# A change to a kernel

A Trainium2 kernel in raw Bass. Each change is traced through the code before it is run; then its result is given, and at the end why.

## The inputs

From the reference program:

~~~python
kernel_name = 'mk_cond_resid_d4_seqx_r4_03d825'
~~~

The reference program's inputs, by name, type and shape:

~~~text
x: float32 [64, 64, 512]
itok_B_1_198: int32 [64]
itok_B_0_7: int32 [64]
itok_B_0_6: int32 [64]
itok_B_0_3: int32 [64]
L0_cond_weights: float32 [200, 64, 64]
L1_cond_weights: float32 [8, 64, 64]
L2_cond_W: float32 [512, 512]
L2_cond_A: float32 [8, 16, 512]
L2_cond_Bm: float32 [8, 512, 16]
L2_cond_scalings: float32 [8]
L3_cond_W_base: float32 [512, 512]
L3_cond_Wt: float32 [512, 512]
L3_cond_A: float32 [4, 16, 512]
L3_cond_B_w: float32 [4, 512, 16]
L3_cond_Wp: float32 [512, 512]
L3_cond_scaling: float32 [4]
~~~

## The kernel

This version passes the check below.

~~~python
from contextlib import ExitStack
import concourse.bass as bass
from concourse import mybir
F32 = mybir.dt.float32
F32R = mybir.dt.float32r
I32 = mybir.dt.int32
ALU = mybir.AluOpType
ACT = mybir.ActivationFunctionType
ET = mybir.EngineType
NP = 32
KC = 4
NX = 4
NS = 4
NTA = 4
NV = 8
NM = 4
NY = 4
NO = 3
NU = 2
QB = 4
A3T, A2T, B2T, B3T, A2N = 0, 256, 768, 1280, 1536
WA_COLS = 2048
ID, MB, AM, SC2, SC3 = 0, 128, 130, 138, 139
CC_COLS = 140
def build(nc, xT, wa, cc, w2, wbt, wt, wpt, w0t, w1, ivec, ireg, out):
    vd = nc.dram_tensor("v_table", (384, 512), F32).ap()
    with ExitStack() as ctx:
        def sb(name, shape, dt=F32):
            return ctx.enter_context(nc.sbuf_tensor(name, shape, dt))
        X = sb("X", [128, NX, 2, KC, 128])
        XS = sb("XS", [128, NS, KC, 256], F32R)
        FH = sb("FH", [128, KC, 512], F32R)
        FL = sb("FL", [128, KC, 512], F32R)
        TA2 = sb("TA2", [128, 8, 8, 16], F32R)
        TA3 = sb("TA3", [128, 8, 4, 8, 16], F32R)
        TAP = sb("TAP", [128, NTA, 8, 64], F32R)
        VP = sb("VP", [128, NV, 512], F32R)
        G3S = VP[:, :, :].rearrange("p (k h) n -> p k h n", h=2)
        W0G = sb("W0G", [128, 2 * QB, 64])
        BD0 = sb("BD0", [128, 2 * QB, 128])
        BD1 = sb("BD1", [128, 2 * QB, 128])
        W1I = sb("W1I", [128, 8, 64])
        MS = sb("MS", [128, NM, 2, 128], F32R)
        YS = sb("YS", [128, NY, 2, 512], F32R)
        W2S = YS
        OUT = sb("OUT", [128, NO, 2, 512])
        WPT = OUT[:, 0:2, :, :].rearrange("p a b n -> p (a b) n")
        B2S = sb("B2S", [128, KC, 2, 128], F32R)
        CU = sb("CU", [128, NU, 256])
        DU = sb("DU", [128, NU, 256])
        UU = sb("UU", [128, NU, 128])
        US = sb("US", [128, NU, 2, 128], F32R)
        WA = sb("WA", [128, WA_COLS])
        CC = sb("CC", [128, CC_COLS])
        W2 = sb("W2", [128, KC, 512])
        G3 = sb("G3", [128, KC, 512])
        WT = sb("WT", [128, KC, 512])
        W1R = sb("W1R", [128, 8, 64])
        PT = sb("PT", [128, KC, 64])
        BASE = sb("BASE", [128, KC, 64])
        AMS = sb("AMS", [128, 8])
        BDM = W1R[:, :, :].rearrange("p a n -> p (a n)")
        BDS = sb("BDS", [128, 2, 512], F32R)
        A2S = sb("A2S", [128, 2, 512], F32R)
        B3S = sb("B3S", [128, KC, 2, 64], F32R)
        WPS = YS
        T3 = sb("T3", [128, 2, 512])
        V2S = sb("V2S", [128, 2, 512], F32R)
        V3S = sb("V3S", [64, 2, 512], F32R)
        IV = sb("IV", [128, 66], I32)
        IX = sb("IX", [128, 64], I32)
        IR = sb("IR", [1, 192], I32)
        bank = {n: ctx.enter_context(nc.psum_tensor(n, [128, 512], F32))
                for n in ("Y0", "Y1", "Y2", "Z0", "Z1", "U0", "U1", "M")}
        PTB, BASEB, BPB = bank["U0"], bank["U0"], bank["M"]
        V3B, V2B = bank["U1"], bank["Y2"]
        A3B = [bank[n] for n in ("M", "Z1", "U1", "Z0")]
        FB = [bank[n] for n in ("Y0", "Y1", "Z0", "Z1")]
        def sem(name):
            return ctx.enter_context(nc.semaphore(name))
        done = {e: sem(f"s_{e}") for e in ("pe", "act", "dve", "pool")}
        place = {e: {} for e in done}
        steps = {e: [] for e in done}
        s_in = {n: sem(f"s_{n}") for n in ("ix", "cc", "wa", "wt", "wpt", "w1")}
        s_w2 = [sem(f"s_w2{k}") for k in range(KC)]
        s_wbt = [sem(f"s_wbt{k}") for k in range(KC)]
        s_x = [sem(f"s_x{i}") for i in range(NX)]
        s_o = [sem(f"s_o{i}") for i in range(NO)]
        s_v = [sem(f"s_v{i}") for i in range(NV)]
        s_g = [sem(f"s_g{i}") for i in range(2)]
        s_vt = sem("s_vt")
        def step(e, name, fn):
            steps[e].append(fn)
            place[e][name] = len(steps[e])
        def after(eng, e, *name):
            eng.wait_ge(done[e], place[e][name])
        def prod(eng, o, pairs):
            for n, (l, r) in enumerate(pairs):
                last = eng.matmul(o, l, r, start=(n == 0), stop=(n == len(pairs) - 1))
            return last
        def twice(ap, n=64):
            return ap.rearrange("p (o n) -> p o n", o=1).broadcast_to([128, 2, n])
        def wa_k(at, n, k):
            return WA[:, at + n * k:at + n * (k + 1)]
        def pe_f(k, l, r):
            def f(eng):
                if (l, r) == (0, 0):
                    after(eng, "act", "w2h", k)
                    after(eng, "dve" if k == 0 else "act", "g3h", k)
                elif r:
                    after(eng, "dve" if k == 0 else "pool", "g3l", k)
                else:
                    after(eng, "pool" if k == 0 else "dve", "w2l", k)
                for c in range(KC):
                    t = slice(128 * c, 128 * c + 128)
                    last = eng.matmul(FB[c][:, :], W2S[:, k, l, t], G3S[:, k, r, :],
                                      start=(k == 0 and l + r == 0), stop=(k == KC - 1 and r == 1))
                return last
            return f
        def pe_v2(eng):
            after(eng, "dve", "b2l")
            return prod(eng, V2B[:, :], [(B2S[:, k, l, :], G3S[:, k, r, :])
                                         for k in range(KC) for l, r in ((0, 0), (0, 1), (1, 0))])
        def pe_pt(eng):
            eng.wait_ge(s_in["wt"], 16)
            for c in range(KC):
                last = prod(eng, PTB[:, 128 * c:128 * c + 128],
                            [(WT[:, k, 128 * c:128 * c + 128], twice(wa_k(A3T, 64, k))) for k in range(KC)])
            return last
        def pe_v3(eng):
            after(eng, "dve", "b3l")
            after(eng, "dve", "wpl")
            return prod(eng, V3B[:, :], [(B3S[:, k, :, :].rearrange("p h n -> p (h n)"), WPS[:, k, r, :])
                                         for k in range(KC) for r in range(2)])
        def pe_bp(eng):
            after(eng, "act", "pt")
            return prod(eng, BPB[:, 0:128], [(wa_k(B2T, 128, k), twice(PT[:, k, :])) for k in range(KC)])
        def pe_base(eng):
            for c in range(KC):
                last = prod(eng, BASEB[:, 128 * c:128 * c + 128],
                            [(W2[:, k, 128 * c:128 * c + 128], twice(PT[:, k, :])) for k in range(KC)])
            return last
        def pe_a3(k):
            def f(eng):
                after(eng, "dve", "a2nl")
                after(eng, "dve", "bdl")
                if k == 1:
                    after(eng, "dve", "fl", 3)
                if k == 2:
                    after(eng, "dve", "v3d")
                if k == 3:
                    after(eng, "dve", "fl", 2)
                t = slice(128 * k, 128 * k + 128)
                return prod(eng, A3B[k][:, :], [(A2S[:, l, t], BDS[:, r, :]) for l, r in ((0, 0), (0, 1), (1, 0))])
            return f
        def pe_m(i):
            def f(eng):
                after(eng, "pool", "bd", i // QB)
                if i == 0:
                    after(eng, "dve", "t3", 0)
                else:
                    after(eng, "dve", "ml", i - 1)
                s = i % (2 * QB)
                return eng.matmul(bank["M"][:, 0:128], BD0[:, s, :], BD1[:, s, :], start=True, stop=True)
            return f
        def pe_lr1(i):
            def f(eng):
                after(eng, "dve", "xl", i)
                after(eng, "dve", "tap", i)
                if i == 0:
                    after(eng, "act", "base")
                elif i == 1:
                    after(eng, "dve", "t3", 2)
                else:
                    after(eng, "dve", "du", i - 2)
                return prod(eng, bank[f"U{i % 2}"][:, 0:256],
                            [(TAP[:, i % NTA, 2 * k:2 * k + 2, :].rearrange("p h n -> p (h n)"),
                              XS[:, i % NS, k, :]) for k in range(KC)])
            return f
        def pe_main(i):
            def f(eng):
                after(eng, "dve", "xl", i)
                if i < 3:
                    after(eng, "dve", "fl", 3)
                    after(eng, "dve", "v2l")
                else:
                    after(eng, "dve", "yl", i - 3)
                o, s = bank[f"Y{i % 3}"][:, :], i % NS
                for k in range(KC):
                    hi, lo = XS[:, s, k, 0:128], XS[:, s, k, 128:256]
                    eng.matmul(o, hi, FH[:, k, :], start=(k == 0), stop=False)
                    eng.matmul(o, hi, FL[:, k, :], start=False, stop=False)
                    last = eng.matmul(o, lo, FH[:, k, :], start=False, stop=False)
                return last
            return f
        def pe_lr2(i):
            def f(eng):
                o = bank[f"Y{i % 3}"][:, :]
                after(eng, "dve", "ul", i)
                eng.wait_ge(s_v[i % NV], 16 * (i // NV + 1))
                eng.matmul(o, US[:, i % NU, 0, :], VP[:, i % NV, :], start=False, stop=False)
                return eng.matmul(o, US[:, i % NU, 1, :], VP[:, i % NV, :], start=False, stop=True)
            return f
        def pe_left(i):
            def f(eng):
                after(eng, "dve", "yl", i)
                after(eng, "dve", "ml", i)
                if i < 2:
                    after(eng, "dve", "t3", 3)
                if i >= 2:
                    after(eng, "act", "out", i - 2)
                m, y = MS[:, i % NM, :, :], YS[:, i % NY, :, :]
                return prod(eng, bank[f"Z{i % 2}"][:, :],
                            [(m[:, 0, :], y[:, 0, :]), (m[:, 0, :], y[:, 1, :]), (m[:, 1, :], y[:, 0, :])])
            return f
        def act_copy(out_, in_, *waits):
            def f(eng):
                for w in waits:
                    w(eng)
                return eng.activation(out_, in_, ACT.Copy)
            return f
        def w_step(e, *name):
            return lambda eng: after(eng, e, *name)
        def w_sem(s, v):
            return lambda eng: eng.wait_ge(s, v)
        def act_vh(dst, src, scale, *waits):
            def f(eng):
                for w in waits:
                    w(eng)
                return eng.activation(dst, src, ACT.Copy, scale=scale)
            return f
        def act_xh(i):
            def f(eng):
                g = i // 2
                eng.wait_ge(s_x[g % NX], 16 * (g // NX + 1))
                if i >= NS:
                    after(eng, "pe", "main", i - NS)
                    after(eng, "pe", "lr1", i - NS)
                return eng.activation(XS[:, i % NS, :, 0:128], X[:, g % NX, i % 2, :, :], ACT.Copy)
            return f
        def act_cu(i):
            def f(eng):
                after(eng, "pe", "lr1", i)
                if i >= NU:
                    after(eng, "dve", "du", i - NU)
                u = bank[f"U{i % 2}"]
                eng.activation(CU[0:64, i % NU, :], u[64:128, 0:256], ACT.Copy)
                return eng.activation(CU[64:128, i % NU, :], u[0:64, 0:256], ACT.Copy)
            return f
        def act_uh(i):
            def f(eng):
                after(eng, "dve", "uu", i)
                if i >= NU:
                    after(eng, "pe", "lr2", i - NU)
                for b in range(2):
                    c = slice(64 * b, 64 * b + 64)
                    last = eng.activation(US[:, i % NU, 0, c], UU[:, i % NU, c], ACT.Copy,
                                          scale=CC[:, MB + b:MB + b + 1])
                return last
            return f
        def act_mh(i):
            def f(eng):
                after(eng, "pe", "m", i)
                if i >= NM:
                    after(eng, "pe", "left", i - NM)
                return eng.activation(MS[:, i % NM, 0, :], bank["M"][:, 0:128], ACT.Copy)
            return f
        def act_yh(i):
            def f(eng):
                after(eng, "pe", "lr2", i)
                if i >= NY:
                    after(eng, "pe", "left", i - NY)
                return eng.activation(YS[:, i % NY, 0, :], bank[f"Y{i % 3}"][:, :], ACT.Copy)
            return f
        def act_out(i):
            def f(eng):
                g = i // 2
                after(eng, "pe", "left", i)
                if g >= NO:
                    eng.wait_ge(s_o[g % NO], 16 * (g // NO))
                return eng.activation(OUT[:, g % NO, i % 2, :], bank[f"Z{i % 2}"][:, :], ACT.Copy)
            return f
        def f32(ap):
            return ap.bitcast(F32)
        def minus(dst, src, high, *waits):
            def f(eng):
                for w in waits:
                    w(eng)
                return eng.tensor_tensor(dst, src, f32(high), ALU.subtract)
            return f
        def plus_identity(t, s, k):
            def f(eng):
                eng.wait_ge(s_in["cc"], 16)
                eng.wait_ge(s, 16)
                d = t[:, k, 128 * k:128 * k + 128]
                return eng.tensor_tensor(d, d, CC[:, ID:ID + 128], ALU.add)
            return f
        def dve_idx(eng):
            eng.wait_ge(s_in["ix"], 32)
            eng.tensor_scalar(IX[:, 0:32], IV[:, 0:32], 64.0, None, ALU.mult)
            return eng.tensor_scalar(IX[:, 32:64], IV[:, 32:64], 16.0, None, ALU.mult)
        def dve_idx2(eng):
            after(eng, "dve", "idx")
            for j in range(2):
                t = IX[:, 32 * j:32 * j + 32]
                last = eng.tensor_tensor(t, t, IV[:, 64 + j:65 + j].broadcast_to([128, 32]), ALU.add)
            return last
        def dve_w1(eng):
            eng.wait_ge(s_in["w1"], 32)
            eng.wait_ge(s_in["cc"], 16)
            for h in range(2):
                p = slice(64 * h, 64 * h + 64)
                last = eng.tensor_tensor(W1I[p, :, :], W1R[p, :, :],
                                         CC[p, 64 * h:64 * h + 64].rearrange("p (o n) -> p o n", o=1)
                                         .broadcast_to([64, 8, 64]), ALU.add)
            return last
        def dve_ams(eng):
            eng.wait_ge(s_in["cc"], 16)
            return eng.tensor_scalar(AMS[:, :], CC[:, AM:AM + 8], CC[:, SC2:SC2 + 1], None, ALU.mult)
        def dve_bdm(eng):
            after(eng, "pe", "bp")
            after(eng, "dve", "ams")
            return eng.tensor_tensor(BDM[:, :].rearrange("p (a n) -> p a n", a=8),
                                     BPB[:, 0:64].rearrange("p (o n) -> p o n", o=1).broadcast_to([128, 8, 64]),
                                     AMS[:, :].rearrange("p (a o) -> p a o", o=1).broadcast_to([128, 8, 64]),
                                     ALU.mult)
        def ta3(k, h):
            return TA3[:, :, :, 2 * k + h, :].rearrange("p a e r -> p (a e) r")
        def dve_t3(k):
            def f(eng):
                after(eng, "pe", "a3", k)
                after(eng, "act", "base")
                if k >= 2:
                    after(eng, "dve", "a3l", k - 2)
                    after(eng, "act", "a3h", k - 2)
                return eng.tensor_tensor(T3[:, k % 2, :].rearrange("p (a n) -> p a n", a=8),
                                         A3B[k][:, :].rearrange("p (a n) -> p a n", a=8),
                                         BASE[:, k:k + 1, :].broadcast_to([128, 8, 64]), ALU.add)
            return f
        def dve_vl(dst, src, scale, high, *waits):
            def f(eng):
                for w in waits:
                    w(eng)
                return eng.scalar_tensor_tensor(out=dst, in0=src, scalar=scale, in1=f32(high),
                                                op0=ALU.mult, op1=ALU.subtract)
            return f
        def dve_xl(i):
            def f(eng):
                after(eng, "act", "xh", i)
                return eng.tensor_tensor(XS[:, i % NS, :, 128:256], X[:, (i // 2) % NX, i % 2, :, :],
                                         f32(XS[:, i % NS, :, 0:128]), ALU.subtract)
            return f
        def dve_tap(i, sel):
            def f(eng):
                if i >= NTA:
                    after(eng, "pe", "lr1", i - NTA)
                if i == 0:
                    after(eng, "dve", "a3l", 3)
                    after(eng, "dve", "a2l")
                for b in range(2):
                    a, e = sel[2 * i + b]
                    c = 32 * b
                    eng.tensor_copy(TAP[:, i % NTA, :, c:c + 16],
                                    TA2[:, bass.DynSlice(a, 1), :, :].rearrange("p o k r -> p (o k) r"))
                    last = eng.tensor_copy(TAP[:, i % NTA, :, c + 16:c + 32],
                                           TA3[:, bass.DynSlice(a, 1), bass.DynSlice(e, 1), :, :]
                                           .rearrange("p o q k r -> p (o q k) r"))
                return last
            return f
        def dve_du(i):
            def f(eng):
                after(eng, "act", "cu", i)
                if i >= NU:
                    after(eng, "dve", "uu", i - NU)
                return eng.tensor_tensor(DU[:, i % NU, :], bank[f"U{i % 2}"][:, 0:256], CU[:, i % NU, :], ALU.add)
            return f
        def dve_uu(i):
            def f(eng):
                after(eng, "dve", "du", i)
                if i >= NU:
                    after(eng, "act", "uh", i - NU)
                    after(eng, "dve", "ul", i - NU)
                d = DU[:, i % NU, :]
                return eng.tensor_tensor(UU[:, i % NU, :], d[:, 0:128], d[:, 128:256], ALU.add)
            return f
        def dve_ul(i):
            def f(eng):
                after(eng, "act", "uh", i)
                for b in range(2):
                    c = slice(64 * b, 64 * b + 64)
                    last = eng.scalar_tensor_tensor(out=US[:, i % NU, 1, c], in0=UU[:, i % NU, c],
                                                    scalar=CC[:, MB + b:MB + b + 1],
                                                    in1=f32(US[:, i % NU, 0, c]), op0=ALU.mult, op1=ALU.subtract)
                return last
            return f
        def dve_ml(i):
            return minus(MS[:, i % NM, 1, :], bank["M"][:, 0:128], MS[:, i % NM, 0, :],
                         w_step("act", "mh", i))
        def dve_yl(i):
            return minus(YS[:, i % NY, 1, :], bank[f"Y{i % 3}"][:, :], YS[:, i % NY, 0, :],
                         w_step("act", "yh", i))
        def pool_zero(eng):
            eng.memset(BD0[:, :, :], 0.0)
            return eng.memset(BD1[:, :, :], 0.0)
        def pool_g3l(k):
            if k == 0:
                return minus(W2S[:, 0, 1, :], W2[:, 0, :], W2S[:, 0, 0, :], w_step("act", "w2h", 0))
            return minus(G3S[:, k, 1, :], G3[:, k, :], G3S[:, k, 0, :], w_step("act", "g3h", k))
        def pool_w0(q, least=0, most=QB):
            def f(eng):
                if q == 0:
                    after(eng, "dve", "idx2")
                if q >= 2:
                    after(eng, "pool", "bd", q - 2)
                for j in range(least, most):
                    i = QB * q + j
                    eng.indirect_dma_start(out=W0G[:, i % (2 * QB), :], out_offset=None, in_=w0t,
                                           in_offset=bass.IndirectOffsetOnAxis(ap=IX[:, i:i + 1], axis=0)
                                           ).then_inc(s_g[q % 2], 16)
            return f
        def pool_v(i):
            def f(eng):
                after(eng, "pool", "bd", i // QB)
                if i == 0:
                    eng.wait_ge(s_vt, 64)
                if i >= NV:
                    after(eng, "pe", "lr2", i - NV)
                eng.indirect_dma_start(out=f32(VP[:, i % NV, :]), out_offset=None, in_=vd,
                                       in_offset=bass.IndirectOffsetOnAxis(ap=IX[:, 32 + i:33 + i], axis=0)
                                       ).then_inc(s_v[i % NV], 16)
            return f
        def pool_bd(q, sel):
            def f(eng):
                if q == 0:
                    after(eng, "pool", "g3l", KC - 1)
                    after(eng, "dve", "w1i")
                    eng.wait_ge(s_in["cc"], 16)
                if q >= 2:
                    after(eng, "pe", "m", QB * (q - 1) - 1)
                for g in range(q, min(q + 2, NP // QB)):
                    eng.wait_ge(s_g[g % 2], 16 * QB * (g // 2 + 1))
                for i in range(max(QB * (q - 1), 0), QB * q):
                    eng.wait_ge(s_v[i % NV], 16 * (i // NV + 1))
                for j in range(QB):
                    i = QB * q + j
                    for b in range(2):
                        p, c = slice(64 * b, 64 * b + 64), slice(64 * b, 64 * b + 64)
                        eng.tensor_copy(BD1[p, i % (2 * QB), c],
                                        W1I[p, bass.DynSlice(sel[2 * i + b], 1), :].rearrange("p o n -> p (o n)"))
                r = slice(QB * (q % 2), QB * (q % 2) + QB)
                for b in range(2):
                    p, c = slice(64 * b, 64 * b + 64), slice(64 * b, 64 * b + 64)
                    last = eng.tensor_tensor(BD0[p, r, c], W0G[p, r, :],
                                             CC[p, 64 * b:64 * b + 64].rearrange("p (o n) -> p o n", o=1)
                                             .broadcast_to([64, QB, 64]), ALU.add)
                return last
            return f
        for k in range(KC):
            for l, r in ((0, 0), (0, 1), (1, 0)) if k == 0 else ((0, 0), (1, 0), (0, 1)):
                step("pe", ("f", k, l, r), pe_f(k, l, r))
        step("pe", ("v2",), pe_v2)
        step("pe", ("pt",), pe_pt)
        step("pe", ("v3",), pe_v3)
        step("pe", ("bp",), pe_bp)
        step("pe", ("base",), pe_base)
        for k in range(KC):
            step("pe", ("a3", k), pe_a3(k))
        step("pe", ("main", 0), pe_main(0))
        step("pe", ("m", 0), pe_m(0))
        step("pe", ("main", 1), pe_main(1))
        step("pe", ("lr1", 0), pe_lr1(0))
        step("pe", ("lr1", 1), pe_lr1(1))
        step("pe", ("m", 1), pe_m(1))
        step("pe", ("main", 2), pe_main(2))
        step("pe", ("lr2", 0), pe_lr2(0))
        step("pe", ("lr1", 2), pe_lr1(2))
        step("pe", ("m", 2), pe_m(2))
        step("pe", ("lr2", 1), pe_lr2(1))
        step("pe", ("lr1", 3), pe_lr1(3))
        step("pe", ("m", 3), pe_m(3))
        step("pe", ("left", 0), pe_left(0))
        for i in range(3, NP):
            step("pe", ("main", i), pe_main(i))
            step("pe", ("lr2", i - 1), pe_lr2(i - 1))
            if i + 1 < NP:
                step("pe", ("lr1", i + 1), pe_lr1(i + 1))
                step("pe", ("m", i + 1), pe_m(i + 1))
            step("pe", ("left", i - 2), pe_left(i - 2))
        step("pe", ("lr2", NP - 1), pe_lr2(NP - 1))
        step("pe", ("left", NP - 2), pe_left(NP - 2))
        step("pe", ("left", NP - 1), pe_left(NP - 1))
        sc2, sc3 = CC[:, SC2:SC2 + 1], CC[0:64, SC3:SC3 + 1]
        a2v = WA[:, A2T:A2T + 512].rearrange("p (k a r) -> p k a r", k=KC, a=8)
        def act_a2h(eng):
            eng.wait_ge(s_in["wa"], 16)
            for k in range(KC):
                last = eng.activation(TA2[:, :, 2 * k, :], a2v[:, k, :, :], ACT.Copy)
            return last
        def dve_a2l(eng):
            after(eng, "act", "a2h")
            for k in range(KC):
                last = eng.tensor_tensor(TA2[:, :, 2 * k + 1, :], a2v[:, k, :, :], f32(TA2[:, :, 2 * k, :]),
                                         ALU.subtract)
            return last
        b2v = WA[:, B2T:B2T + 512].rearrange("p (k n) -> p k n", k=KC)
        b3v = WA[:, B3T:B3T + 256].rearrange("p (k n) -> p k n", k=KC)
        a2n = WA[:, A2N:A2N + 512]
        last_f = ("pe", "f", KC - 1, 0, 1)
        step("act", ("w2h", 0), act_copy(W2S[:, 0, 0, :], W2[:, 0, :], w_step("dve", "g2", 0)))
        for k in range(1, KC):
            step("act", ("w2h", k), act_copy(W2S[:, k, 0, :], W2[:, k, :], w_step("dve", "g2", k)))
            step("act", ("g3h", k), act_copy(G3S[:, k, 0, :], G3[:, k, :], w_step("dve", "g3", k)))
        step("act", ("b2h",), act_copy(B2S[:, :, 0, :], b2v, w_sem(s_in["wa"], 16)))
        step("act", ("b3h",), act_copy(B3S[:, :, 0, :], b3v, w_sem(s_in["wa"], 16)))
        step("act", ("a2h",), act_a2h)
        step("act", ("a2nh",), act_copy(A2S[:, 0, :], a2n))
        step("act", ("xh", 0), act_xh(0))
        for c in range(KC):
            step("act", ("fh", c), act_copy(FH[:, c, :], FB[c][:, :], w_step(*last_f)))
        step("act", ("v2h",), act_vh(V2S[:, 0, :], V2B[:, :], sc2, w_step("pe", "v2"), w_sem(s_in["cc"], 16)))
        step("act", ("wph",), act_copy(WPS[:, :, 0, :], WPT[:, :, :], w_sem(s_in["wpt"], 16)))
        step("act", ("pt",), act_copy(PT[:, :, :], PTB[:, :].rearrange("p (k n) -> p k n", k=KC)[:, :, 0:64],
                                      w_step("pe", "pt")))
        step("act", ("xh", 1), act_xh(1))
        step("act", ("v3c",), act_copy(T3[0:64, 0, :], V3B[64:128, :], w_step("pe", "v3")))
        step("act", ("v3h",), act_vh(V3S[:, 0, :], T3[0:64, 1, :], sc3, w_step("dve", "v3d")))
        step("act", ("bdh",), act_copy(BDS[:, 0, :], BDM[:, :], w_step("dve", "bdm")))
        step("act", ("xh", 2), act_xh(2))
        step("act", ("base",), act_copy(BASE[:, :, :], BASEB[:, :].rearrange("p (k n) -> p k n", k=KC)[:, :, 0:64],
                                        w_step("pe", "base")))
        for k in range(KC):
            step("act", ("a3h", k), act_copy(ta3(k, 0), T3[:, k % 2, :].rearrange("p (c r) -> p c r", r=16),
                                             w_step("dve", "t3", k)))
        for i in range(NP + 3):
            if i < NP:
                step("act", ("cu", i), act_cu(i))
            if i >= 3:
                step("act", ("out", i - 3), act_out(i - 3))
            if i < NP:
                step("act", ("uh", i), act_uh(i))
                step("act", ("mh", i), act_mh(i))
            if i + 3 < NP:
                step("act", ("xh", i + 3), act_xh(i + 3))
            if 1 <= i <= NP:
                step("act", ("yh", i - 1), act_yh(i - 1))
        def g3h0(eng):
            after(eng, "dve", "g3", 0)
            return eng.tensor_copy(G3S[:, 0, 0, :], G3[:, 0, :])
        def v3d(eng):
            after(eng, "act", "v3c")
            return eng.tensor_tensor(T3[0:64, 1, :], V3B[0:64, :], T3[0:64, 0, :], ALU.add)
        for k in range(KC):
            step("dve", ("g2", k), plus_identity(W2, s_w2[k], k))
            step("dve", ("g3", k), plus_identity(G3, s_wbt[k], k))
            if k == 0:
                step("dve", ("g3h", 0), g3h0)
                step("dve", ("g3l", 0), minus(G3S[:, 0, 1, :], G3[:, 0, :], G3S[:, 0, 0, :], w_step("dve", "g3h", 0)))
            else:
                step("dve", ("w2l", k), minus(W2S[:, k, 1, :], W2[:, k, :], W2S[:, k, 0, :], w_step("act", "w2h", k)))
            if k == 1:
                step("dve", ("idx",), dve_idx)
                step("dve", ("idx2",), dve_idx2)
        step("dve", ("b2l",), minus(B2S[:, :, 1, :], b2v, B2S[:, :, 0, :], w_step("act", "b2h")))
        step("dve", ("b3l",), minus(B3S[:, :, 1, :], b3v, B3S[:, :, 0, :], w_step("act", "b3h")))
        step("dve", ("ams",), dve_ams)
        step("dve", ("w1i",), dve_w1)
        step("dve", ("xl", 0), dve_xl(0))
        for c in range(KC):
            step("dve", ("fl", c), minus(FL[:, c, :], FB[c][:, :], FH[:, c, :], w_step("act", "fh", c)))
        step("dve", ("v2l",), dve_vl(V2S[:, 1, :], V2B[:, :], sc2, V2S[:, 0, :], w_step("act", "v2h")))
        step("dve", ("wpl",), minus(WPS[:, :, 1, :], WPT[:, :, :], WPS[:, :, 0, :], w_step("act", "wph")))
        step("dve", ("a2nl",), minus(A2S[:, 1, :], a2n, A2S[:, 0, :], w_step("act", "a2nh")))
        step("dve", ("xl", 1), dve_xl(1))
        step("dve", ("v3d",), v3d)
        step("dve", ("v3l",), dve_vl(V3S[:, 1, :], T3[0:64, 1, :], sc3, V3S[:, 0, :], w_step("act", "v3h")))
        step("dve", ("bdm",), dve_bdm)
        step("dve", ("bdl",), minus(BDS[:, 1, :], BDM[:, :], BDS[:, 0, :], w_step("act", "bdh")))
        step("dve", ("a2l",), dve_a2l)
        step("dve", ("xl", 2), dve_xl(2))
        step("dve", ("t3", 0), dve_t3(0))
        step("dve", ("t3", 1), dve_t3(1))
        for k in range(KC):
            step("dve", ("a3l", k), minus(ta3(k, 1), T3[:, k % 2, :].rearrange("p (c r) -> p c r", r=16),
                                          ta3(k, 0), w_step("act", "a3h", k)))
            if k + 2 < KC:
                step("dve", ("t3", k + 2), dve_t3(k + 2))
        selp, seld = {}, {}
        def loads(eng_t, off, count, most):
            return nc.values_load_multi_w_load_instructions(
                IR[0:1, off:off + count], engines=[eng_t], min_val=0, max_val=most,
                skip_runtime_bounds_check_because="rows of the adapter tables, by the reference")[1]
        def load_ae(g):
            def f(eng):
                a = loads(ET.DVE, 64 + 16 * g, 16, 7)
                e = loads(ET.DVE, 128 + 16 * g, 16, 3)
                for b in range(16):
                    seld[16 * g + b] = (a[b], e[b])
            return f
        pre = {("dve", ("ams",)): load_ae(0)}
        for i in range(2):
            step("dve", ("tap", i), dve_tap(i, seld))
        for i in range(NP + 1):
            if i < NP:
                step("dve", ("du", i), dve_du(i))
                step("dve", ("uu", i), dve_uu(i))
                step("dve", ("ul", i), dve_ul(i))
            if i + 2 < NP:
                if (i + 2) % 8 == 0:
                    pre[("dve", ("tap", i + 2))] = load_ae((i + 2) // 8)
                step("dve", ("tap", i + 2), dve_tap(i + 2, seld))
            if i < NP:
                step("dve", ("ml", i), dve_ml(i))
            if i + 3 < NP:
                step("dve", ("xl", i + 3), dve_xl(i + 3))
            if i >= 1:
                step("dve", ("yl", i - 1), dve_yl(i - 1))
        def load_w1(g):
            def f(eng):
                for b, v in enumerate(loads(ET.Pool, 32 * g, 32, 7)):
                    selp[32 * g + b] = v
            return f
        pool = [(("zero",), pool_zero), (("w2l", 0), pool_g3l(0)), (None, pool_w0(0, 0, 1)),
                (("g3l", 1), pool_g3l(1)), (None, pool_w0(0, 1, 2)), (("g3l", 2), pool_g3l(2)),
                (None, pool_w0(0, 2, 3)), (("g3l", 3), pool_g3l(3)), (None, pool_w0(0, 3, 4)),
                (None, pool_w0(1)), (("bd", 0), pool_bd(0, selp))]
        NQ = NP // QB
        for q in range(NQ):
            pool += [(None, pool_v(QB * q + j)) for j in range(QB)]
            if q + 2 < NQ:
                pool.append((None, pool_w0(q + 2)))
            if q + 1 < NQ:
                pool.append((("bd", q + 1), pool_bd(q + 1, selp)))
        n = 0
        for name, _ in pool:
            if name is not None:
                n += 1
                place["pool"][name] = n
        def run(e, eng):
            names = {v: k for k, v in place[e].items()}
            for n, fn in enumerate(steps[e]):
                first = pre.get((e, names[n + 1]))
                if first:
                    first(eng)
                fn(eng).then_inc(done[e], 1)
        block = ctx.enter_context(nc.Block())
        @block.sync
        def _(eng):
            for k in range(KC):
                eng.dma_start(W2[:, k, :], w2[:, k, :]).then_inc(s_w2[k], 16)
                eng.dma_start(G3[:, k, :], wbt[:, k, :]).then_inc(s_wbt[k], 16)
                if k == 0:
                    eng.dma_start(CC[:, :], cc).then_inc(s_in["cc"], 16)
                if k == 1:
                    eng.dma_start(IV[:, :], ivec).then_inc(s_in["ix"], 16)
                    eng.dma_start(IR[:, :], ireg).then_inc(s_in["ix"], 16)
            eng.dma_start(WA[:, :], wa).then_inc(s_in["wa"], 16)
            for h in range(2):
                eng.dma_start(W1R[64 * h:64 * h + 64, :, :], w1).then_inc(s_in["w1"], 16)
            eng.dma_start(WT[:, :, :], wt).then_inc(s_in["wt"], 16)
            def load_x(g):
                if g >= NX:
                    after(eng, "dve", "xl", 2 * (g - NX) + 1)
                eng.dma_start(X[:, g % NX, :, :, :], xT[g]).then_inc(s_x[g % NX], 16)
            def store(g):
                after(eng, "act", "out", 2 * g + 1)
                eng.dma_start(out[256 * g:256 * g + 256, :].rearrange("(j p) n -> p j n", p=128),
                              OUT[:, g % NO, :, :]).then_inc(s_o[g % NO], 16)
            load_x(0)
            eng.dma_start(WPT[:, :, :], wpt).then_inc(s_in["wpt"], 16)
            load_x(1)
            after(eng, "dve", "v2l")
            for h in range(2):
                eng.dma_start(vd[192 * h:192 * h + 128, :], f32(V2S[:, h, :])).then_inc(s_vt, 16)
            after(eng, "dve", "v3l")
            for h in range(2):
                eng.dma_start(vd[192 * h + 128:192 * h + 192, :], f32(V3S[:, h, :])).then_inc(s_vt, 16)
            for g in range(2, NX):
                load_x(g)
            for g in range(NP // 2):
                if g + NX < NP // 2:
                    load_x(g + NX)
                store(g)
            for s in range(NO):
                eng.wait_ge(s_o[s], 16 * len(range(s, NP // 2, NO)))
        @block.tensor
        def _(eng):
            run("pe", eng)
        @block.scalar
        def _(eng):
            run("act", eng)
        @block.vector
        def _(eng):
            run("dve", eng)
        @block.gpsimd
        def _(eng):
            for name, fn in pool:
                if name is not None and name[0] == "bd" and name[1] % 4 == 0:
                    eng.wait_ge(s_in["ix"], 32)
                    load_w1(name[1] // 4)(eng)
                last = fn(eng)
                if name is not None:
                    last.then_inc(done["pool"], 1)
def kernel(x, itok_B_1_198, itok_B_0_7, itok_B_0_6, itok_B_0_3, L0_cond_weights, L1_cond_weights,
           L2_cond_W, L2_cond_A, L2_cond_Bm, L2_cond_scalings, L3_cond_W_base, L3_cond_Wt, L3_cond_A,
           L3_cond_B_w, L3_cond_Wp, L3_cond_scaling):
    import numpy as np
    import concourse.bacc as bacc
    from concourse.bass_utils import run_bass_kernel_spmd
    f = lambda a: np.asarray(a)
    x = f(x)
    i0, i1, ia, ie = (f(a) for a in (itok_B_1_198, itok_B_0_7, itok_B_0_6, itok_B_0_3))
    def chunks(m):
        n = m.shape[1]
        return m.reshape(4, 128, n).transpose(1, 0, 2).reshape(128, 4 * n)
    a2, b2, a3, b3 = f(L2_cond_A), f(L2_cond_Bm), f(L3_cond_A), f(L3_cond_B_w)
    wa = np.concatenate([
        chunks(a3.transpose(2, 0, 1).reshape(512, 64)),
        chunks(a2.transpose(2, 0, 1).reshape(512, 128)),
        chunks(b2.transpose(1, 0, 2).reshape(512, 128)),
        chunks(b3.transpose(1, 0, 2).reshape(512, 64)),
        a2.reshape(128, 512)], axis=1)
    p = np.arange(128)
    masks = ((p // 32) % 2)[:, None] == np.arange(2)[None, :]
    am = (p // 16)[:, None] == np.arange(8)[None, :]
    sc2 = np.repeat(f(L2_cond_scalings), 16)[:, None]
    sc3 = np.concatenate([np.repeat(f(L3_cond_scaling), 16)] * 2)[:, None]
    cc = np.concatenate([np.eye(128, dtype=np.float32), masks.astype(np.float32), am.astype(np.float32),
                         sc2, sc3], axis=1)
    xT = x.reshape(4096, 512).T.reshape(4, 128, 16, 2, 128).transpose(2, 1, 3, 0, 4)
    layer = (p // 16) % 2
    icon = np.stack([p % 64, (p // 64) * 192 + layer * 128 + p % 16], axis=1).astype(np.int32)
    ivec = np.concatenate([
        np.repeat(i0.reshape(32, 2).T, 64, axis=0),
        np.stack([np.repeat(np.stack([ia.reshape(32, 2).T, ie.reshape(32, 2).T], axis=1), 16, axis=1)] * 2)
        .reshape(128, 32),
        icon], axis=1)
    ireg = np.concatenate([i1, ia, ie])[None, :]
    arrays = {
        "xT": xT, "wa": wa, "cc": cc,
        "w2": chunks(f(L2_cond_W)), "wbt": chunks(f(L3_cond_W_base).T),
        "wt": chunks(f(L3_cond_Wt)), "wpt": chunks(f(L3_cond_Wp).T),
        "w0t": f(L0_cond_weights).transpose(0, 2, 1).reshape(12800, 64),
        "w1": f(L1_cond_weights).transpose(1, 0, 2),
        "ivec": ivec, "ireg": ireg,
    }
    arrays = {n: np.ascontiguousarray(a) for n, a in arrays.items()}
    nc = bacc.Bacc("TRN2", target_bir_lowering=False, num_devices=1)
    ap = {n: nc.dram_tensor(n, a.shape, mybir.dt.from_np(a.dtype), kind="ExternalInput").ap()
          for n, a in arrays.items()}
    out = nc.dram_tensor("out", (64, 64, 512), F32, kind="ExternalOutput").ap()
    for n in ("w2", "wbt", "wt", "wpt"):
        ap[n] = ap[n].rearrange("p (k n) -> p k n", k=4)
    build(nc, **ap, out=out.rearrange("b c t -> (b c) t"))
    r = run_bass_kernel_spmd(nc, [arrays], core_ids=[0])
    return r.results[0]["out"]
~~~

## The check

Each version is built for the chip and then run in the instruction-level simulator with its race detector on. The run must end, and the outputs must be finite and agree with the reference within bounds. A version can fail by a data race, a semaphore race, a deadlock, NaN or inf, wrong values, a read of memory that it has not written, or a refusal by the build. The simulator fills memory that was never written with NaN and refuses most reads of bytes that still belong to an earlier tile.

## Change 1, to the kernel above

~~~diff
--- before.py
+++ after.py
@@ -75,6 +75,7 @@
         PTB, BASEB, BPB = bank["U0"], bank["U0"], bank["M"]
         V3B, V2B = bank["U1"], bank["Y2"]
         A3B = [bank[n] for n in ("M", "Z1", "U1", "Z0")]
+        MB2 = [bank["M"][:, 256 * j:256 * j + 128] for j in range(2)]
         FB = [bank[n] for n in ("Y0", "Y1", "Z0", "Z1")]
         def sem(name):
             return ctx.enter_context(nc.semaphore(name))
@@ -129,9 +130,12 @@
             return last
         def pe_v3(eng):
             after(eng, "dve", "b3l")
-            after(eng, "dve", "wpl")
-            return prod(eng, V3B[:, :], [(B3S[:, k, :, :].rearrange("p h n -> p (h n)"), WPS[:, k, r, :])
-                                         for k in range(KC) for r in range(2)])
+            for k in range(KC):
+                after(eng, "dve", "wpl", k)
+                for r in range(2):
+                    last = eng.matmul(V3B[:, :], B3S[:, k, :, :].rearrange("p h n -> p (h n)"), WPS[:, k, r, :],
+                                      start=(k + r == 0), stop=(k + r == KC))
+            return last
         def pe_bp(eng):
             after(eng, "act", "pt")
             return prod(eng, BPB[:, 0:128], [(wa_k(B2T, 128, k), twice(PT[:, k, :])) for k in range(KC)])
@@ -158,10 +162,10 @@
                 after(eng, "pool", "bd", i // QB)
                 if i == 0:
                     after(eng, "dve", "t3", 0)
-                else:
-                    after(eng, "dve", "ml", i - 1)
+                if i >= 2:
+                    after(eng, "dve", "ml", i - 2)
                 s = i % (2 * QB)
-                return eng.matmul(bank["M"][:, 0:128], BD0[:, s, :], BD1[:, s, :], start=True, stop=True)
+                return eng.matmul(MB2[i % 2], BD0[:, s, :], BD1[:, s, :], start=True, stop=True)
             return f
         def pe_lr1(i):
             def f(eng):
@@ -263,7 +267,7 @@
                 after(eng, "pe", "m", i)
                 if i >= NM:
                     after(eng, "pe", "left", i - NM)
-                return eng.activation(MS[:, i % NM, 0, :], bank["M"][:, 0:128], ACT.Copy)
+                return eng.activation(MS[:, i % NM, 0, :], MB2[i % 2], ACT.Copy)
             return f
         def act_yh(i):
             def f(eng):
@@ -330,6 +334,8 @@
             def f(eng):
                 after(eng, "pe", "a3", k)
                 after(eng, "act", "base")
+                if k < 2:
+                    after(eng, "dve", "v3l")
                 if k >= 2:
                     after(eng, "dve", "a3l", k - 2)
                     after(eng, "act", "a3h", k - 2)
@@ -394,7 +400,7 @@
                 return last
             return f
         def dve_ml(i):
-            return minus(MS[:, i % NM, 1, :], bank["M"][:, 0:128], MS[:, i % NM, 0, :],
+            return minus(MS[:, i % NM, 1, :], MB2[i % 2], MS[:, i % NM, 0, :],
                          w_step("act", "mh", i))
         def dve_yl(i):
             return minus(YS[:, i % NY, 1, :], bank[f"Y{i % 3}"][:, :], YS[:, i % NY, 0, :],
@@ -517,14 +523,15 @@
         step("act", ("xh", 0), act_xh(0))
         for c in range(KC):
             step("act", ("fh", c), act_copy(FH[:, c, :], FB[c][:, :], w_step(*last_f)))
+        for k in range(KC):
+            step("act", ("wph", k), act_copy(WPS[:, k, 0, :], WPT[:, k, :], w_sem(s_in["wpt"], 16)))
         step("act", ("v2h",), act_vh(V2S[:, 0, :], V2B[:, :], sc2, w_step("pe", "v2"), w_sem(s_in["cc"], 16)))
-        step("act", ("wph",), act_copy(WPS[:, :, 0, :], WPT[:, :, :], w_sem(s_in["wpt"], 16)))
         step("act", ("pt",), act_copy(PT[:, :, :], PTB[:, :].rearrange("p (k n) -> p k n", k=KC)[:, :, 0:64],
                                       w_step("pe", "pt")))
         step("act", ("xh", 1), act_xh(1))
         step("act", ("v3c",), act_copy(T3[0:64, 0, :], V3B[64:128, :], w_step("pe", "v3")))
+        step("act", ("bdh",), act_copy(BDS[:, 0, :], BDM[:, :], w_step("dve", "bdm")))
         step("act", ("v3h",), act_vh(V3S[:, 0, :], T3[0:64, 1, :], sc3, w_step("dve", "v3d")))
-        step("act", ("bdh",), act_copy(BDS[:, 0, :], BDM[:, :], w_step("dve", "bdm")))
         step("act", ("xh", 2), act_xh(2))
         step("act", ("base",), act_copy(BASE[:, :, :], BASEB[:, :].rearrange("p (k n) -> p k n", k=KC)[:, :, 0:64],
                                         w_step("pe", "base")))
@@ -537,8 +544,8 @@
             if i >= 3:
                 step("act", ("out", i - 3), act_out(i - 3))
             if i < NP:
+                step("act", ("mh", i), act_mh(i))
                 step("act", ("uh", i), act_uh(i))
-                step("act", ("mh", i), act_mh(i))
             if i + 3 < NP:
                 step("act", ("xh", i + 3), act_xh(i + 3))
             if 1 <= i <= NP:
@@ -567,14 +574,15 @@
         step("dve", ("xl", 0), dve_xl(0))
         for c in range(KC):
             step("dve", ("fl", c), minus(FL[:, c, :], FB[c][:, :], FH[:, c, :], w_step("act", "fh", c)))
+        for k in range(KC):
+            step("dve", ("wpl", k), minus(WPS[:, k, 1, :], WPT[:, k, :], WPS[:, k, 0, :], w_step("act", "wph", k)))
         step("dve", ("v2l",), dve_vl(V2S[:, 1, :], V2B[:, :], sc2, V2S[:, 0, :], w_step("act", "v2h")))
-        step("dve", ("wpl",), minus(WPS[:, :, 1, :], WPT[:, :, :], WPS[:, :, 0, :], w_step("act", "wph")))
         step("dve", ("a2nl",), minus(A2S[:, 1, :], a2n, A2S[:, 0, :], w_step("act", "a2nh")))
         step("dve", ("xl", 1), dve_xl(1))
         step("dve", ("v3d",), v3d)
-        step("dve", ("v3l",), dve_vl(V3S[:, 1, :], T3[0:64, 1, :], sc3, V3S[:, 0, :], w_step("act", "v3h")))
         step("dve", ("bdm",), dve_bdm)
         step("dve", ("bdl",), minus(BDS[:, 1, :], BDM[:, :], BDS[:, 0, :], w_step("act", "bdh")))
+        step("dve", ("v3l",), dve_vl(V3S[:, 1, :], T3[0:64, 1, :], sc3, V3S[:, 0, :], w_step("act", "v3h")))
         step("dve", ("a2l",), dve_a2l)
         step("dve", ("xl", 2), dve_xl(2))
         step("dve", ("t3", 0), dve_t3(0))
@@ -603,13 +611,12 @@
             if i < NP:
                 step("dve", ("du", i), dve_du(i))
                 step("dve", ("uu", i), dve_uu(i))
+                step("dve", ("ml", i), dve_ml(i))
                 step("dve", ("ul", i), dve_ul(i))
             if i + 2 < NP:
                 if (i + 2) % 8 == 0:
                     pre[("dve", ("tap", i + 2))] = load_ae((i + 2) // 8)
                 step("dve", ("tap", i + 2), dve_tap(i + 2, seld))
-            if i < NP:
-                step("dve", ("ml", i), dve_ml(i))
             if i + 3 < NP:
                 step("dve", ("xl", i + 3), dve_xl(i + 3))
             if i >= 1:
~~~

### Trace

1. The hunks in order:
- New `MB2`: bank M columns 0:128 and 256:384.
- `pe_v3`: waits on `wpl` per k, with an explicit start/stop.
- `pe_m`: waits on `ml` i-2 instead of i-1 and writes `MB2[i % 2]`.
- `act_mh` and `dve_ml` read `MB2[i % 2]`.
- `dve_t3`: a wait on `v3l` for k<2.
- ACT order: `wph` split into four, ahead of `v2h`; `bdh` before `v3h`; `mh` before `uh`.
- DVE order: `wpl` split into four, ahead of `v2l`; `v3l` after `bdl`; `ml` before `ul`.

2. `MB2` addresses. A bank is [128, 512] F32, 2048 bytes per partition. Half 0 is bytes 0 to 511 and half 1 is bytes 1024 to 1535. Both lie in the single tensor "M", so in one bank, on all 128 partitions. Shapes of the matmul output and its readers remain [128,128] fp32.

3. `pe_v3` flags. k+r is 0 only at (0,0), so start is set once. k+r equals 4 only at (3,1), since r is at most 1 and k at most 3; stop lands on the last matmul. The steps `("wpl", k)` exist for k = 0..3, so each `after` finds its name. No `wph` or `wpl` reference without k is left.

4. Does the earlier `wph` overwrite `W2S`, which shares YS? `wph` k follows all four `fh` on ACT, and `fh` waits on `last_f`, the last F matmul, `("f", 3, 0, 1)`. PE matmuls complete in program order, so all `W2S` reads are over. `pe_v2` uses `B2S` and `G3S` only, so moving ahead of `v2h` exposes nothing. `wph` waits for `wpt` at 16. That DMA is issued after `load_x(0)` and before sync waits for `v2l`, so there is no cycle. Each `wpl` k waits on its own `wph` k.

5. `v3l` moved. DVE: `v3d`, `bdm`, `bdl`, `v3l`. ACT: `v3c`, `bdh`, `v3h`. `bdh` needs `bdm`, which needs `bp`; `bp` needs `pt`, earlier on ACT. `bdl` needs `bdh`, and `v3l` needs `v3h`, next on ACT. The chain runs through without a cycle.

6. Can `t3` overwrite T3 before `v3l` or `v3h` has read slot 1? `t3` 1 writes T3 slot 1. The new line `after(eng, "dve", "v3l")` holds it, and `v3l` itself waited on `v3h`. `t3` 0 writes slot 0, read by `v3d`, which `v3l` reaches through `v3h`. The added wait closes this. V3S stores wait on `v3l` as well.

7. `bdm` overwrites W1R, which `w1i` reads. `bdm` waits on `bp`; PE ran `v3` before it, which waited on `wpl` 3, a DVE step later than `w1i` whose semaphore value counts it. Ordered.

8. Loop order and deadlock. ACT trip i is `cu`, `out`, `mh`, `uh`; DVE is `du`, `uu`, `ml`, `ul`. PE has `m` i before `lr2` i, so `lr2` i needing `ul` i, which follows `ml` i and `mh` i, needs only an earlier PE step. `mh` i also needs `left` i-4. For i=4, PE runs main 3, lr2 2, lr1 4, m 4, left 1; left 0 precedes them. At i=31, `left` 27 is in an earlier trip too. Pool `bd` q needs m 4(q-1)-1 and the V gathers up to 4q-1, the last of which waits on `lr2` 4q-9. All precede m 4q. No deadlock is seen.

9. Reuse of one half. `m` 2 writes half 0 after `ml` 0, which follows `mh` 0. `m` 31 writes half 1 after `ml` 29. The bytes themselves are safe.

10. Does anything keep `m` 1 from the bank while half 0 is read? At i=1, `pe_m` waits only for `bd` 0. PE order is m 0, main 1, lr1 0, lr1 1, m 1. The waits between `m` 0 and it are `xl` 0, `xl` 1, `fl` 3, `v2l`, `tap` 0, `tap` 1, `base` and `t3` 2. Both taps are traced before `ml` 0 on DVE, and `base` precedes `mh` 0 on ACT. None covers either reader. `mh` 0 waits for `m` 0 and follows `cu` 0, which needs `lr1` 0; it may start while `lr1` 1 or `m` 1 runs. So `mh` 0 and `ml` 0, reading bank M, are unordered with the write by `m` 1 in bank M.

11. A middle trip: `m` 10 follows main 9, lr2 8, lr1 10. `lr1` 10 waits on `tap` 10, traced in DVE trip 8 after `ml` 8. `lr2` 8 waits on `ul` 8. Neither reaches `ml` 9 or `mh` 9. The last pair, `m` 31 against `mh` 30 and `ml` 30, is the same. The removed wait on `ml` i-1 was the only guard.

12. Do different columns excuse it? The Trainium skill's PSUM page says a TensorE write and a ScalarE or VectorE read of the same bank and quadrant at once collide even at disjoint columns, with wrong data possible, and asks for guards by bank × quadrant. Here all four quadrants are shared.

13. `start=True` in one half clears written-bits over the bank, but not data; every M group here is one matmul, so no partial sum is lost and values would hold apart from the collision.

14. Weighing. The YS, T3 and queue-order moves are closed by named waits. The single fault is the split of one bank between PE and its readers, first at `m` 1 against `mh` 0 and `ml` 0, recurring each trip. The forecast is a bank conflict reported as a data race. What remains open is only whether the detector judges by bank or by byte; by byte, nothing found here would fail.

Verdict before the run: it fails with a data race (chance of passing: 20 in 100).

### Result

The version failed with a data race.

~~~text
PsumBankConflict: PSUM bank conflict (core 0): Activation READ(M) and the earlier PE WRITE(M) both use PSUM bank 7, partitions 0-31, and nothing orders them: the earlier instruction is PE instruction #150 and engine Activation is only synchronized with PE instructions through #145.
Prior Instruction I-338 :  PE Matmult wait:S[s_pool]>=6 out=[dt.float32@M_set+256:[[512, 128], [1, 128]]] in=[dt.float32@BD1_set+128:[[1024, 128], [1, 128]], dt.float32@BD0_set+128:[[1024, 128], [1, 128]]] start_tensor_calc=True stop_tensor_calc=True tile_size=(128, 128) tile_position=(0, 0)  update:S[s_pe]++1
Current Instruction I-1453 : ACT Activation wait:S[s_pe]>=23 out=[dt.float32r@MS_set:[[1024, 128], [1, 128]]] in=[dt.float32@M_set:[[512, 128], [1, 128]], 0, 1, 0] func=ActivationFunctionType.Copy  update:S[s_act]++1
~~~

## Trying a fix

Step 10 found it. I-338, writing `M_set+256` as PE #150, is `m` 1; I-1453, waiting for `s_pe` 23, is `mh` 0. #145 ends `lr1` 0, reached through `cu` 0. The split halves share bank 7, so `pe_m` must wait for `ml` i-1.

~~~diff
--- before.py
+++ after.py
@@ -163,6 +163,6 @@
                 if i == 0:
                     after(eng, "dve", "t3", 0)
-                if i >= 2:
-                    after(eng, "dve", "ml", i - 2)
+                if i >= 1:
+                    after(eng, "dve", "ml", i - 1)
                 s = i % (2 * QB)
                 return eng.matmul(MB2[i % 2], BD0[:, s, :], BD1[:, s, :], start=True, stop=True)
~~~

`ml` i-1 itself waits for `mh` i-1, so one wait orders both readers of bank M before the next write, in every trip. The new risk is a cycle: `ml` i stands behind `out` i-3 and `mh` i, but `m` i+1 already follows `left` i-3, `lr1` i and `m` i on PE. The other reordered steps keep their named waits and the halves stay, so a hidden second fault looks unlikely. Chance of passing: 94 in 100.

The patched version passed the check.

The run confirms that the restored wait removes the reported conflict, and no second fault showed; the patched version was not run on a chip. The patch cures the fault by real ordering. It gives up the overlap of `m` i with the readers of `m` i-1, so the two halves of `MB2` remain but no longer serve as a double buffer. The other reordered steps stay in place, though no run tested any of them alone.

## Why change 1 failed

The deciding rule is the one on the Trainium skill's PSUM page: guard by bank × quadrant, not by address. Before the change, `after(eng, "dve", "ml", i - 1)` protected these lines, because `ml` i-1 itself waits for `mh` i-1.

A chip would be harmed if the accesses overlapped in time. The page reports a `PSUM_COLLISION` error and mostly wrong data for a colliding reader, even at disjoint columns.

The trace in hindsight. Step 10 decided it, with the list of waits ahead of `m` 1 on PE. Step 12 gave the rule that makes disjoint columns no excuse.

The result settles the doubt left in step 14: the detector judges by bank. The message names only the ACT reader. The `ml` 0 pair and the later trips follow from the code but were not reported; the wait in the patched version covers them too.

To carry over. When a PSUM buffer is doubled by splitting one bank into column halves and the wait is relaxed from i-1 to i-2, check that every read or write of the neighbouring half by another engine is still ordered against the next TensorE write, wherever the two share a quadrant. The guard is needed per bank × quadrant, however far apart the columns lie.
